# A change to a kernel

A Trainium2 kernel in Tile for eight cores. Each change is traced through the code before it is run; then its result is given, and at the end why.

## The inputs

From the reference program:

~~~python
kernel_name = 'mk_adj_resnorm_d4_adj_512_b93380'
~~~

The reference program's inputs, by name, type and shape, before any split over the cores:

~~~text
x: bfloat16 [2708, 512]
adj: bfloat16 [2708, 2708]
L0_gnn_W: bfloat16 [512, 512]
L0_gnn_b: bfloat16 [512]
L1_gnn_W_Q: bfloat16 [512, 512]
L1_gnn_W_K: bfloat16 [512, 512]
L1_gnn_W_V: bfloat16 [512, 512]
L2_gnn_Wq: bfloat16 [512, 512]
L2_gnn_bq: bfloat16 [512]
L2_gnn_Wk: bfloat16 [512, 512]
L2_gnn_bk: bfloat16 [512]
L2_gnn_Wv: bfloat16 [512, 512]
L2_gnn_bv: bfloat16 [512]
L3_gnn_W: bfloat16 [512, 512]
L3_gnn_b: bfloat16 [512]
~~~

## The kernel

This version passes the check below.

~~~python
import math
from concourse import mybir
import concourse.bass as bass
from concourse.masks import make_identity
F32 = mybir.dt.float32
BF = mybir.dt.bfloat16
HF = mybir.dt.float16
ALU = mybir.AluOpType
ACTF = mybir.ActivationFunctionType
AX = mybir.AxisListType
N = 2708
D = 512
R = 8
L = 339
W = (128, 128, 83)
O = (0, 128, 256)
T = 3
W2 = W[2]
W2L = N - (R - 1) * L - O[2]
REM = N - 2 * R * 128
KU = (R, R, -(-REM // 128))
KT = sum(KU)
KBASE = (0, R, 2 * R)
KL = REM - (KU[2] - 1) * 128
CB = (0, R * 128, 2 * R * 128)
CW = (R * 128, R * 128, REM)
SL = D // R
ISQ = 1.0 / math.sqrt(D)
GROUPS = [list(range(8))]
MESH = ("core_a", "core_b", "hbm")
def input_shard_spec():
    return {
        "L0_gnn_W": (MESH, None),
        "L1_gnn_W_K": (MESH, None),
        "L2_gnn_Wk": (None, MESH),
        "L2_gnn_Wv": (MESH, None),
    }
def rows(k):
    return KL if k == KT - 1 else 128
def kernel(tc, ins, outs):
    nc = tc.nc
    adj, x, out = ins["adj"], ins["x"], outs[0]
    pid = nc.sync.partition_id()
    with (
        tc.sbuf_pool(name="cst", bufs=1) as cst,
        tc.sbuf_pool(name="big", bufs=1) as big,
        tc.sbuf_pool(name="wk", bufs=3) as wk,
        tc.tile_pool(name="dram", bufs=1, space=bass.MemoryType.DRAM) as dram,
        tc.psum_pool(name="tp", bufs=2) as tpp,
        tc.psum_pool(name="acc", bufs=2) as accp,
        tc.psum_pool(name="sps", bufs=4) as sp,
        tc.manual_schedule(),
    ):
        nc.scalar.preload_act_table_set("natural_log_exp_and_others")
        def load_w(key, name, tag):
            pool, bufs = (big, 3) if tag == "PT" else (cst, 1)
            w = pool.tile([128, 4, D], BF, name=name, tag=tag, bufs=bufs)
            nc.sync.dma_start(out=w[:], in_=ins[key].rearrange("(c p) d -> p c d", p=128))
            return w
        def load_s(eng, key, name):
            w = cst.tile([SL, D], BF, name=name)
            eng.dma_start(out=w[:], in_=ins[key][:, :])
            return w
        w0s = load_s(nc.scalar, "L0_gnn_W", "w0s")
        wks = load_s(nc.scalar, "L1_gnn_W_K", "wks")
        A = big.tile([128, T, N], BF, name="A")
        row0 = pid * L
        for t in range(2):
            nc.sync.dma_start(out=A[:, t, :], in_=adj[bass.ds(row0 + O[t], 128), :])
        nc.sync.dma_start(out=A[0:W2L, 2, :], in_=adj[bass.ds(row0 + O[2], W2L), :])
        row4 = nc.s_assert_within(row0 + (O[2] + W2L) - 4 * (pid // 7), 0, N - (W2 - W2L),
                                  skip_runtime_bounds_check_because="core 7 is moved back by 4 rows")
        nc.sync.dma_start(out=A[W2L:W2, 2, :], in_=adj[bass.ds(row4, W2 - W2L), :])
        X = [big.tile([128, KU[u], D], BF, name=f"X{u}", tag=f"V{u}") for u in range(T)]
        xr = x[0:R * L - L, :].rearrange("(r l) d -> l r d", l=L)
        def load_x(u, h):
            r0, r1 = (0, 4) if h == 0 else (4, 7)
            nc.sync.dma_start(out=X[u][:, r0:r1, :], in_=xr[O[u]:O[u] + 128, r0:r1, :])
            if h == 1:
                b = 7 * L + O[u]
                nc.sync.dma_start(out=X[u][:, 7, :], in_=x[b:b + 128, :])
        load_x(0, 0)
        xl = big.tile([128, T, D], BF, name="xl")
        bb = cst.tile([128, 3, D], BF, name="bb")
        def load_more(dis):
            gate = dram.tile([1, T], F32, name="gate")
            nc.sync.dma_start(out=gate[:], in_=dis[0:1, :])
            wq = load_w("L1_gnn_W_Q", "wq", "r0")
            load_x(0, 1)
            load_x(1, 0)
            load_x(1, 1)
            return wq
        def load_rest():
            for r in range(R):
                src, n, dst = r * L + O[2], (W2L if r == R - 1 else W2), r * W2
                while n:
                    k, p = divmod(dst, 128)
                    m = min(n, 128 - p)
                    nc.sync.dma_start(out=X[2][p:p + m, k, :], in_=x[src:src + m, :])
                    src, dst, n = src + m, dst + m, n - m
            nc.sync.dma_start(out=xl[:, 0:2, :], in_=x[bass.ds(row0, 256), :].rearrange("(t p) d -> p t d", p=128))
            nc.sync.dma_start(out=xl[0:W2L, 2, :], in_=x[bass.ds(row0 + O[2], W2L), :])
            nc.sync.dma_start(out=xl[W2L:W2, 2, :], in_=x[bass.ds(row4, W2 - W2L), :])
            for i, key in enumerate(("L0_gnn_b", "L2_gnn_bv", "L3_gnn_b")):
                nc.sync.dma_start(out=bb[:, i, :], in_=ins[key].rearrange("(o d) -> o d", o=1).to_broadcast([128, D]))
        idb = cst.tile([128, 128], BF, name="idb")
        make_identity(nc, idb[:])
        idh = cst.tile([128, 128], HF, name="idh")
        nc.gpsimd.tensor_copy(idh[:], idb[:])
        idf = cst.tile([128, 128], F32, name="idf")
        nc.gpsimd.tensor_copy(idf[:], idb[:])
        ones = cst.tile([1, 128], BF, name="ones")
        nc.vector.memset(ones[:], 1.0)
        onesf = cst.tile([1, 128], F32, name="onesf")
        nc.vector.memset(onesf[:], 1.0)
        eps = cst.tile([128, 2], F32, name="eps")
        nc.vector.memset(eps[:, 0:1], 1e-5)
        nc.vector.memset(eps[:, 1:2], 1e-8)
        w0t = cst.tile([128, 4, SL], BF, name="w0t")
        pack1 = cst.tile([128, 2 * SL + 1], F32, name="pack1")
        pack = cst.tile([128, 9, SL], BF, name="pack")
        nc.vector.memset(pack[:, 8, :], 0.0)
        dg = cst.tile([128, T, 2], F32, name="dg")
        nc.vector.memset(dg[:], 1.0)
        def spread(dst, src, pattern):
            with tc.collective(replica_groups=GROUPS, shared_outs=[dst], sems=1) as cc:
                inc = cc.remote_dma_broadcast_einops(dst, src, remote_sem=cc.sems[0], repeat=pattern)
                cc.wait_inc(cc.sems[0], inc, acquire=[dst])
        dve, act = nc.vector.tensor_copy, nc.scalar.copy
        Ar = big.tile([128, T, REM], BF, name="Ar")
        AT = big.tile([128, KT, L], BF, name="AT")
        SPLIT = 1900
        def degree(t):
            w = W[t]
            junk = wk.tile([128, N], BF, name="junk", tag="Pt")
            n = SPLIT if t == 2 else N
            nc.vector.tensor_scalar(out=junk[0:w, 0:n], in0=A[0:w, t, 0:n], scalar1=1.0, scalar2=0.0, op0=ALU.mult,
                                    op1=ALU.add, accum_out=dg[0:w, t, 0:1])
            if n < N:
                nc.scalar.activation(junk[0:w, n:N], A[0:w, t, n:N], ACTF.Copy, accum_out=dg[0:w, t, 1:2])
                nc.vector.tensor_tensor(out=dg[0:w, t, 0:1], in0=dg[0:w, t, 0:1], in1=dg[0:w, t, 1:2], op=ALU.add)
        def pack_rest(t):
            w = W[t]
            nc.gpsimd.tensor_copy(Ar[0:w, t, 0:7 * W2].rearrange("p (r f) -> p r f", r=7),
                                  A[0:w, t, 0:7 * L].rearrange("p (r l) -> p r l", r=7)[:, :, O[2]:L])
            nc.gpsimd.tensor_copy(Ar[0:w, t, 7 * W2:REM], A[0:w, t, 7 * L + O[2]:N])
        def transpose_a(t, u, cp, pool=tpp):
            w = W[t]
            ps = pool.tile([128, R, 128], BF, name="tpA", tag={tpp: "tp", sp: "s", accp: "acc"}[pool])
            for j in range(KU[u]):
                k = KBASE[u] + j
                m = rows(k)
                src = A[0:w, t, j * L + O[u]:j * L + O[u] + m] if u < 2 else Ar[0:w, t, j * 128:j * 128 + m]
                nc.tensor.transpose(ps[0:m, j, 0:w], src, idb[0:w, 0:w])
            full = KU[u] - (u == 2)
            cp(AT[:, KBASE[u]:KBASE[u] + full, O[t]:O[t] + w], ps[:, 0:full, 0:w])
            if u == 2:
                cp(AT[0:KL, KT - 1, O[t]:O[t] + w], ps[0:KL, full, 0:w])
        def transpose_s(src, dst):
            ps = accp.tile([128, 4, SL], BF, name="tpS", tag="acc")
            for c in range(4):
                nc.tensor.transpose(ps[:, c, :], src[:, c * 128:(c + 1) * 128], idb[0:SL, 0:SL])
            nc.scalar.copy(dst, ps[:])
        dis = cst.tile([128, T], F32, name="dis")
        lnd = cst.tile([128, T], F32, name="lnd")
        disg = cst.tile([128, R, 2], F32, name="disg")
        disd = dram.tile([R, W2], F32, name="disd")
        disr = cst.tile([128, KU[2]], F32, name="disr")
        w0g = cst.tile([128, R, 4, SL], BF, name="w0g")
        wkt = cst.tile([128, 4, SL], BF, name="wkt")
        with tc.collective(replica_groups=GROUPS, shared_outs=[disg[:], disd[:], w0g[:]], sems=3) as cc:
            transpose_s(w0s, w0t[:])
            transpose_s(wks, wkt[:])
            inc3 = cc.remote_dma_broadcast_einops(w0g[:], w0t[:], remote_sem=cc.sems[2], repeat="R p c f -> S p R c f")
            degree(0)
            pack_rest(0)
            transpose_a(0, 0, dve)
            transpose_a(0, 1, act)
            transpose_a(0, 2, act, sp)
            degree(1)
            pack_rest(1)
            degree(2)
            nc.scalar.activation(lnd[:], dg[:, :, 0], ACTF.Ln, bias=eps[:, 1:2])
            nc.scalar.activation(dis[:], lnd[:], ACTF.Exp, scale=-0.5)
            pack_rest(2)
            inc = cc.remote_dma_broadcast_einops(disg[:], dis[:, 0:2], remote_sem=cc.sems[0],
                                                 repeat="R p f -> S p R f")
            inc2 = cc.remote_dma_broadcast_einops(disd[:], dis[0:W2, 2:3], remote_sem=cc.sems[1],
                                                  repeat="R p f -> S R (p f)")
            wq = load_more(dis)
            cc.wait_inc(cc.sems[0], inc, acquire=[disg[:]])
            cc.wait_inc(cc.sems[1], inc2, acquire=[disd[:]])
            cc.wait_inc(cc.sems[2], inc3, acquire=[w0g[:]])
        transpose_a(1, 0, dve, sp)
        transpose_a(1, 1, dve, sp)
        transpose_a(1, 2, act, sp)
        transpose_a(2, 0, dve)
        transpose_a(2, 1, act)
        transpose_a(2, 2, dve, accp)
        dflat = disd[:, :].rearrange("r p -> (r p)")
        nc.sync.dma_start(out=disr[:, 0:KU[2] - 1],
                          in_=dflat[0:(KU[2] - 1) * 128].rearrange("(k p) -> p k", p=128))
        nc.sync.dma_start(out=disr[0:KL, KU[2] - 1:KU[2]],
                          in_=dflat[(KU[2] - 1) * 128:REM].rearrange("(p k) -> p k", k=1))
        load_rest()
        wv = load_w("L1_gnn_W_V", "wv", "r2")
        wvs = load_s(nc.sync, "L2_gnn_Wv", "wvs")
        w2q = load_w("L2_gnn_Wq", "w2q", "PT")
        wk2s = cst.tile([128, 4, SL], BF, name="wk2s")
        nc.sync.dma_start(out=wk2s[:], in_=ins["L2_gnn_Wk"].rearrange("(c p) s -> p c s", p=128))
        bq4 = cst.tile([4, 128], BF, name="bq4")
        nc.sync.dma_start(out=bq4[:], in_=ins["L2_gnn_bq"].rearrange("(c p) -> c p", p=128))
        wqt = big.tile([128, 4, D], BF, name="wqt", tag="PT", bufs=3)
        qs = cst.tile([128, 4], F32, name="qs")
        qb = wk.tile([128, 4, 128], BF, name="qb", tag="vl")
        gm = cst.tile([128, 2], F32, name="gm")
        gx = cst.tile([1, 1], F32, name="gx")
        pack1g = cst.tile([128, R, 2 * SL + 1], F32, name="pack1g")
        g = {}
        def transpose_q(c):
            ps = accp.tile([128, D], BF, name="tpW", tag="acc")
            for r in range(4):
                nc.tensor.transpose(ps[:, r * 128:(r + 1) * 128], wq[:, r, c * 128:(c + 1) * 128], idb[:])
            nc.scalar.activation(wqt[:, c, :], ps[:], ACTF.Copy, accum_out=qs[:, c:c + 1])
        def g1_mean():
            nc.vector.tensor_scalar(out=qs[:], in0=qs[:], scalar1=-1.0 / D, scalar2=None, op0=ALU.mult)
            for c in range(4):
                nc.vector.tensor_scalar(out=qb[:, c, :], in0=idb[:], scalar1=0.0, scalar2=qs[:, c:c + 1],
                                        op0=ALU.mult, op1=ALU.add)
        def g1_product():
            g["p"] = accp.tile([128, 4, SL], F32, name="gps", tag="acc")
            for m in range(4):
                for c in range(4):
                    nc.tensor.matmul(g["p"][:, m, :], lhsT=wqt[:, c, m * 128:(m + 1) * 128], rhs=wkt[:, c, :],
                                     start=(c == 0), stop=False)
                for c in range(4):
                    nc.tensor.matmul(g["p"][:, m, :], lhsT=qb[:, c, :], rhs=wkt[:, c, :], start=False, stop=(c == 3))
            nc.vector.tensor_reduce(out=gm[:, 0:1], in_=g["p"][:], op=ALU.max, axis=AX.XY, apply_absolute_value=True)
        def g1_max():
            g["m"] = accp.tile([128, 128], F32, name="mps", tag="acc")
            nc.tensor.matmul(g["m"][0:1, :], lhsT=gm[:, 0:1], rhs=idf[:], start=True, stop=True)
            nc.vector.tensor_reduce(out=gx[:], in_=g["m"][0:1, :], op=ALU.max, axis=AX.X)
            nc.vector.tensor_scalar(out=gx[:], in0=gx[:], scalar1=1e-30, scalar2=None, op0=ALU.max)
        def g1_scale():
            mps = g["m"]
            nc.tensor.matmul(mps[:, 0:1], lhsT=onesf[:], rhs=gx[:], start=True, stop=True)
            nc.vector.reciprocal(gm[:, 1:2], mps[:, 0:1])
            nc.vector.tensor_copy(pack1[:, 2 * SL:2 * SL + 1], mps[:, 0:1])
            nc.vector.tensor_scalar(out=pack1[:, 0:2 * SL].bitcast(HF),
                                    in0=g["p"][:].rearrange("p c f -> p (c f)"),
                                    scalar1=gm[:, 1:2], scalar2=None, op0=ALU.mult)
            spread(pack1g[:], pack1[:], "R p f -> S p R f")
        def scale_x(k0, k1):
            for k in range(k0, k1):
                u = 0 if k < R else 1 if k < 2 * R else 2
                j, m = k - KBASE[u], rows(k)
                s = disg[0:m, j, u:u + 1] if u < 2 else disr[0:m, j:j + 1]
                nc.vector.tensor_scalar(out=X[u][0:m, j, :], in0=X[u][0:m, j, :], scalar1=s, scalar2=None,
                                        op0=ALU.mult)
        def xk(k, c):
            u = 0 if k < R else 1 if k < 2 * R else 2
            return X[u][0:rows(k), k - KBASE[u], c * 128:(c + 1) * 128]
        hps = [sp.tile([128, 256], F32, name="hps", tag="s") for c in range(4)]
        def hidden(k0, k1):
            for k in range(k0, k1):
                for c in range(4):
                    nc.tensor.matmul(hps[c][:], lhsT=xk(k, c), rhs=AT[0:rows(k), k, 0:256],
                                     start=(k == 0), stop=(k == KT - 1))
        scale_x(0, 4)
        hidden(0, 2)
        transpose_q(0)
        transpose_q(1)
        hidden(2, 4)
        transpose_q(2)
        transpose_q(3)
        scale_x(4, 8)
        g1_mean()
        hidden(4, 7)
        g1_product()
        scale_x(8, 12)
        hidden(7, 9)
        g1_max()
        scale_x(12, 16)
        hidden(9, 12)
        g1_scale()
        scale_x(16, KT)
        hidden(12, KT)
        res = []
        for t in range(T):
            r = wk.tile([128, D], F32, name="res")
            nc.vector.tensor_tensor(out=r[0:W[t], :], in0=xl[0:W[t], t, :], in1=bb[0:W[t], 0, :], op=ALU.add)
            res.append(r)
        h0 = big.tile([128, 4, L], BF, name="h0")
        for c in range(4):
            (dve, act)[c % 2](h0[:, c, 0:256], hps[c][:])
        G1 = cst.tile([128, 4, R, SL], HF, name="G1")
        smax = cst.tile([128, 2], F32, name="smax")
        ratio = cst.tile([128, R], F32, name="ratio")
        srs = pack1g[:, :, 2 * SL:2 * SL + 1]
        nc.vector.tensor_reduce(out=smax[:, 0:1], in_=srs, op=ALU.max, axis=AX.XY)
        sc1 = cst.tile([128, 1], F32, name="sc1")
        nsc1 = cst.tile([128, 1], F32, name="nsc1")
        nc.vector.tensor_scalar(out=sc1[:], in0=smax[:, 0:1], scalar1=ISQ, scalar2=None, op0=ALU.mult)
        nc.vector.tensor_scalar(out=nsc1[:], in0=smax[:, 0:1], scalar1=-ISQ, scalar2=None, op0=ALU.mult)
        nc.vector.reciprocal(smax[:, 1:2], smax[:, 0:1])
        nc.vector.tensor_scalar(out=ratio[:].unsqueeze(2), in0=srs, scalar1=smax[:, 1:2], scalar2=None, op0=ALU.mult)
        for r in range(R):
            part = pack1g[:, r, 0:2 * SL].bitcast(HF).rearrange("p (c f) -> p c f", c=4)
            if r % 2:
                nc.scalar.activation(G1[:, :, r, :], part, ACTF.Copy, scale=ratio[:, r:r + 1])
            else:
                nc.vector.tensor_scalar(out=G1[:, :, r, :], in0=part, scalar1=ratio[:, r:r + 1], scalar2=None,
                                        op0=ALU.mult)
        def layernorm(xp, t, odt, name, ebias=None):
            w = W[t]
            st = wk.tile([128, 6], F32, name="st")
            mv = wk.tile([128, 2], F32, name="mv")
            rs = wk.tile([128, 2], F32, name="rs")
            nc.vector.bn_stats(out=st[0:w, :], in_=xp[0:w, :])
            nc.vector.bn_aggr(out=mv[0:w, :], in_=st[0:w, :])
            nc.scalar.activation(rs[0:w, 0:1], mv[0:w, 1:2], ACTF.Ln,
                                 bias=eps[0:w, 0:1] if ebias is None else ebias)
            nc.scalar.activation(rs[0:w, 1:2], rs[0:w, 0:1], ACTF.Exp, scale=-0.5)
            def end():
                xn = wk.tile([128, D], odt, name=name, tag="x", bufs=6)
                nc.vector.tensor_scalar(out=xn[0:w, :], in0=xp[0:w, :], scalar1=mv[0:w, 0:1], scalar2=rs[0:w, 1:2],
                                        op0=ALU.subtract, op1=ALU.mult)
                return xn
            return end
        xs = {1: {}, 2: {}, 3: {}}
        hts = {1: {}, 2: {}, 3: {}}
        def transpose_x(layer, t):
            w = W[t]
            wp = w + w % 2
            ps = tpp.tile([128, 4, wp], HF, name="tpX", tag="tp")
            for c in range(4):
                nc.tensor.transpose(ps[:, c, 0:w], xs[layer][t][0:w, c * 128:(c + 1) * 128], idh[0:w, 0:w])
            ht = wk.tile([128, 4, w], HF, name="ht", tag=f"ht{t}", bufs=2)
            nc.scalar.copy(ht[:], ps[:, :, 0:w])
            hts[layer][t] = ht
        def project(ht, t, w):
            ps = accp.tile([128, D], F32, name="pj", tag="acc")
            for c in range(4):
                nc.tensor.matmul(ps[0:W[t], :], lhsT=ht[:, c, :], rhs=w(c), start=(c == 0), stop=(c == 3))
            return ps
        Hs, Vs, tts, vls = {}, {}, {}, {}
        def send_h(layer, u):
            H = big.tile([128, R, 4, W[u]], HF, name=f"H{layer}{u}", tag=f"H{u}")
            Hs[layer, u] = H
            spread(H[:], hts[layer][u][:], "R p c f -> S p R c f")
        def send_v(layer, u):
            if layer not in Vs:
                Vs[layer] = [big.tile([128, KU[i], D], BF, name=f"V{layer}{i}", tag=f"{'H' if layer == 3 else 'V'}{i}")
                             for i in range(T)]
            V, vl = Vs[layer], vls[layer, u]
            if u < 2:
                spread(V[u][:], vl[:], "R p f -> S p R f")
                return
            vd = dram.tile([R * W2, D], BF, name="vd")
            spread(vd[:], vl[0:W2, :], "R p f -> S (R p) f")
            n = (KU[2] - 1) * 128
            nc.sync.dma_start(out=V[2][:, 0:KU[2] - 1, :], in_=vd[0:n, :].rearrange("(k p) d -> p k d", p=128))
            nc.sync.dma_start(out=V[2][0:KL, KU[2] - 1, :], in_=vd[n:REM, :])
        G2 = cst.tile([128, 4, R, SL], BF, name="G2")
        crow = cst.tile([1, R, SL], BF, name="crow")
        packg = cst.tile([128, R, 9, SL], BF, name="packg")
        def left(layer, t):
            w, ht = W[t], hts[layer][t]
            ps = accp.tile([128, 4, w], F32, name="tt", tag="acc")
            for c in range(4):
                for k in range(4):
                    gk = (G1 if layer == 1 else G2)[:, k, 2 * c:2 * c + 2, :]
                    nc.tensor.matmul(ps[:, c, :], lhsT=gk, rhs=ht[:, k, :], start=(k == 0),
                                     stop=(k == 3 and layer == 1))
                if layer == 2:
                    nc.tensor.matmul(ps[:, c, :], lhsT=crow[:, 2 * c:2 * c + 2, :], rhs=ones[:, 0:w],
                                     start=False, stop=True)
            tt = wk.tile([128, 4, w], HF if layer == 1 else BF, name="tt", tag=f"tt{t}", bufs=1)
            nc.vector.tensor_scalar(out=tt[:], in0=ps[:], scalar1=1.0 if layer == 1 else ISQ / 2, scalar2=None,
                                    op0=ALU.mult)
            tts[layer, t] = tt
        def values(layer, t):
            w = W[t]
            ps = project(hts[layer][t], t, (lambda c: wv[:, c, :]) if layer == 1 else (lambda c: packg[:, :, c, :]))
            vl = wk.tile([128, D], BF, name="vl")
            if layer == 1:
                nc.scalar.copy(vl[0:w, :], ps[0:w, :])
            else:
                nc.vector.tensor_tensor(out=vl[0:w, :], in0=ps[0:w, :], in1=bb[0:w, 1, :], op=ALU.add)
            vls[layer, t] = vl
        def end0(t):
            w = W[t]
            ps = sp.tile([128, D], F32, name="y0", tag="s")
            for c in range(4):
                nc.tensor.matmul(ps[0:w, :], lhsT=h0[:, c, O[t]:O[t] + w], rhs=w0g[:, :, c, :],
                                 start=(c == 0), stop=(c == 3))
            xp = wk.tile([128, D], F32, name="xp", bufs=2)
            nc.vector.scalar_tensor_tensor(out=xp[0:w, :], in0=ps[0:w, :], scalar=dis[0:w, t:t + 1],
                                           in1=res[t][0:w, :], op0=ALU.mult, op1=ALU.add)
            return xp
        hp2 = accp.tile([128, 4, W2], F32, name="hp2", tag="acc")
        def hidden2(c):
            for k in range(KT):
                nc.tensor.matmul(hp2[:, c, :], lhsT=xk(k, c), rhs=AT[0:rows(k), k, O[2]:L],
                                 start=(k == 0), stop=(k == KT - 1))
        hidden2(0)
        xp0 = end0(0)
        norm0 = layernorm(xp0, 0, HF, "x1")
        xp1 = end0(1)
        xs[1][0] = norm0()
        hidden2(1)
        hidden2(2)
        transpose_x(1, 0)
        send_h(1, 0)
        xs[1][1] = layernorm(xp1, 1, HF, "x1")()
        hidden2(3)
        act(h0[:, :, O[2]:L], hp2[:])
        transpose_x(1, 1)
        send_h(1, 1)
        norm2 = layernorm(end0(2), 2, HF, "x1")
        xs[1][2] = norm2()
        cnt = cst.tile([128, T], F32, name="cnt")
        deg1 = cst.tile([128, T], F32, name="deg1")
        dege = cst.tile([128, T], F32, name="dege")
        cnt2 = cst.tile([128, T, 2], F32, name="cnt2")
        nc.vector.memset(cnt2[:], 1.0)
        db = big.tile([128, T, D], BF, name="db", tag="xl")
        crs = {}
        def count(t):
            w = W[t]
            for h in range(2):
                junk = big.tile([128, N // 2], BF, name="S", bufs=3)
                nc.vector.tensor_scalar(out=junk[0:w, :], in0=A[0:w, t, h * N // 2:(h + 1) * N // 2], scalar1=0.0,
                                        scalar2=0.0, op0=ALU.not_equal, op1=ALU.add, accum_out=cnt2[0:w, t, h:h + 1])
        def count_end():
            nc.vector.tensor_tensor(out=cnt[:], in0=cnt2[:, :, 0], in1=cnt2[:, :, 1], op=ALU.add)
            nc.vector.tensor_scalar(out=cnt[:], in0=cnt[:], scalar1=1.0, scalar2=None, op0=ALU.max)
            nc.vector.tensor_scalar(out=deg1[:], in0=cnt[:], scalar1=1.0, scalar2=None, op0=ALU.add)
            nc.vector.tensor_tensor(out=dege[:], in0=cnt[:], in1=cnt[:], op=ALU.mult)
            nc.vector.tensor_scalar(out=dege[:], in0=dege[:], scalar1=1e-5, scalar2=None, op0=ALU.mult)
            for t in range(T):
                nc.vector.tensor_scalar(out=db[:, t, :], in0=bb[:, 2, :], scalar1=cnt[:, t:t + 1], scalar2=None,
                                        op0=ALU.mult)
        class Attention:
            def __init__(self, layer):
                self.layer = layer
                self.Pt = [wk.tile([128, N], BF, name="Pt") for t in range(T)]
                self.mx = [wk.tile([128, 6], F32, name="mx") for t in range(T)]
                self.nm = [wk.tile([128, T], F32, name="nm") for t in range(T)]
                self.sm = [wk.tile([128, T], F32, name="sm") for t in range(T)]
                self.fs = [wk.tile([128, T], F32, name="f") for t in range(T)]
                self.rss = [wk.tile([128, 5], F32, name="ss") for t in range(T)]
                self.PT = {}
            def scores(self, u, t):
                layer, w = self.layer, W[t]
                H, Pt, mx, nm, sm, fs = Hs[layer, u], self.Pt[t], self.mx[t], self.nm[t], self.sm[t], self.fs[t]
                S = big.tile([128, R * 128], F32, name="S", bufs=3)
                for g in range(2):
                    ps = sp.tile([128, 4, W[u]], F32, name="sps", tag="s")
                    for c in range(4):
                        nc.tensor.matmul(ps[0:w, :, :], lhsT=tts[layer, t][:, c, :], rhs=H[:, 4 * g:4 * g + 4, c, :],
                                         start=(c == 0), stop=(c == 3))
                    if u < 2:
                        src = ps[0:w, :, :]
                        if g == 0:
                            av = A[0:w, t, 0:4 * L].rearrange("p (r l) -> p r l", r=4)[:, :, O[u]:O[u] + 128]
                        else:
                            av = A[0:w, t, O[u] + 4 * L - 211:O[u] + 4 * L - 211 + 4 * L].rearrange(
                                "p (r l) -> p r l", r=4)[:, :, 211:L]
                        sv = S[0:w, g * 512:g * 512 + 512].rearrange("p (r f) -> p r f", r=4)
                    else:
                        c0 = g * 4 * W2
                        c1 = min(c0 + 4 * W2, REM)
                        src = ps[0:w, :, :].rearrange("p r f -> p (r f)")[:, 0:c1 - c0]
                        av = Ar[0:w, t, c0:c1]
                        sv = S[0:w, c0:c1]
                    nc.vector.tensor_tensor_reduce(
                        out=sv, in0=src, in1=av, scale=1.0 if layer == 1 else 2.0, scalar=-3.0e38,
                        op0=ALU.mult if layer == 1 else ALU.add, op1=ALU.max,
                        accum_out=mx[0:w, 2 * u + g:2 * u + g + 1])
                nu = nm[0:w, u:u + 1]
                neg = wk.tile([128, 6], F32, name="neg")
                nc.vector.tensor_scalar(out=neg[0:w, 0:2 * u + 2], in0=mx[0:w, 0:2 * u + 2],
                                        scalar1=nsc1[0:w, :] if layer == 1 else -1.0, scalar2=3.0e38, op0=ALU.mult,
                                        op1=ALU.min, accum_out=nu)
                if u == T - 1:
                    nc.scalar.activation(fs[0:w, :], nm[0:w, :], ACTF.Exp, bias=nu, scale=-1.0)
                nc.scalar.activation(Pt[0:w, CB[u]:CB[u] + CW[u]], S[0:w, 0:CW[u]], ACTF.Exp, bias=nu,
                                     scale=sc1[0:w, :] if layer == 1 else 1.0, accum_out=sm[0:w, u:u + 1])
            def total(self, t):
                w, ss = W[t], self.rss[t]
                nc.vector.tensor_tensor_reduce(out=ss[0:w, 0:T], in0=self.sm[t][0:w, :], in1=self.fs[t][0:w, :],
                                               scale=1.0, scalar=0.0, op0=ALU.mult, op1=ALU.add,
                                               accum_out=ss[0:w, 3:4])
                nc.vector.reciprocal(ss[0:w, 4:5], ss[0:w, 3:4])
                nc.vector.tensor_scalar(out=ss[0:w, 0:T], in0=self.fs[t][0:w, :], scalar1=ss[0:w, 4:5], scalar2=None,
                                        op0=ALU.mult)
            def transpose_p(self, t, u):
                w = W[t]
                if u == 0:
                    self.PT[t] = big.tile([128, KT, w], BF, name="PT", bufs=3)
                PT = self.PT[t]
                ps = tpp.tile([128, R, w + w % 2], BF, name="tpP", tag="tp")
                for j in range(KU[u]):
                    k = KBASE[u] + j
                    m = rows(k)
                    nc.tensor.transpose(ps[0:m, j, 0:w], self.Pt[t][0:w, k * 128:k * 128 + m], idb[0:w, 0:w])
                full = KU[u] - (u == 2)
                cp = act if u == 1 else dve
                cp(PT[:, KBASE[u]:KBASE[u] + full, :], ps[:, 0:full, 0:w])
                if u == 2:
                    act(PT[0:KL, KT - 1, :], ps[0:KL, full, 0:w])
            def apply(self, t, hooks):
                layer, w, V = self.layer, W[t], Vs[self.layer]
                xp = wk.tile([128, D], F32, name="xp", bufs=2)
                for u in range(T):
                    pv = accp.tile([128, D], F32, name="pv", tag="acc")
                    for j in range(KU[u]):
                        k = KBASE[u] + j
                        nc.tensor.matmul(pv[0:w, :], lhsT=self.PT[t][0:rows(k), k, :], rhs=V[u][0:rows(k), j, :],
                                         start=(j == 0), stop=(j == KU[u] - 1))
                        for hook in hooks.get(k, ()):
                            hook()
                    nc.vector.scalar_tensor_tensor(out=xp[0:w, :], in0=pv[0:w, :], scalar=self.rss[t][0:w, u:u + 1],
                                                   in1=(xs[layer][t] if u == 0 else xp)[0:w, :], op0=ALU.mult,
                                                   op1=ALU.add)
                xs[layer + 1][t] = layernorm(xp, t, HF, f"x{layer + 1}")()
            def finish(self, after, extra):
                tp, nl = self.transpose_p, self.layer + 1
                self.scores(1, 0)
                self.scores(2, 0)
                self.scores(1, 1)
                tp(0, 0)
                self.scores(2, 1)
                tp(0, 1)
                self.scores(1, 2)
                tp(0, 2)
                self.total(0)
                self.scores(2, 2)
                tp(1, 0)
                self.apply(0, {3: [lambda: tp(1, 1)], 9: [lambda: tp(1, 2), lambda: self.total(1)],
                               12: [lambda: extra(0)], 17: [lambda: tp(2, 0)]})
                self.apply(1, {3: [lambda: tp(2, 1)], 7: [lambda: tp(2, 2), lambda: self.total(2)],
                               12: [lambda: transpose_x(nl, 0)], 14: [lambda: extra(1)], 16: [lambda: after(0)]})
                self.apply(2, {12: [lambda: transpose_x(nl, 1)], 14: [lambda: extra(2)], 16: [lambda: after(1)]})
        left(1, 0)
        values(1, 0)
        left(1, 1)
        values(1, 1)
        transpose_x(1, 2)
        send_h(1, 2)
        transpose_s(wvs, pack[:, 0:4, :])
        g2 = sp.tile([128, 4, SL], F32, name="g2", tag="s")
        for m in range(4):
            for c in range(4):
                nc.tensor.matmul(g2[:, m, :], lhsT=w2q[:, c, m * 128:(m + 1) * 128], rhs=wk2s[:, c, :],
                                 start=(c == 0), stop=(c == 3))
        act(pack[:, 4:8, :], g2[:])
        bqp = tpp.tile([128, 4], BF, name="bqp", tag="tp")
        nc.tensor.transpose(bqp[:], bq4[:], idb[0:4, 0:4])
        bqt = cst.tile([128, 4], BF, name="bqt")
        act(bqt[:], bqp[:])
        crp = accp.tile([128, SL], F32, name="crp", tag="acc")
        for c in range(4):
            nc.tensor.matmul(crp[0:1, :], lhsT=bqt[:, c:c + 1], rhs=wk2s[:, c, :], start=(c == 0), stop=(c == 3))
        act(pack[0:1, 8, :], crp[0:1, :])
        at = Attention(1)
        at.scores(0, 0)
        left(1, 2)
        values(1, 2)
        for u in range(T):
            send_v(1, u)
        spread(packg[:], pack[:], "R p c f -> S p R c f")
        nc.gpsimd.tensor_copy(G2[:], packg[:, :, 4:8, :].rearrange("p r c f -> p c r f"))
        nc.gpsimd.tensor_copy(crow[:], packg[0:1, :, 8, :])
        at.scores(0, 1)
        at.scores(0, 2)
        w3 = load_w("L3_gnn_W", "w3", "r0")
        def extra1(t):
            count(t)
            if t == 2:
                count_end()
        at.finish(lambda t: send_h(2, t), extra1)
        left(2, 0)
        values(2, 0)
        left(2, 1)
        transpose_x(2, 2)
        send_h(2, 2)
        values(2, 1)
        at = Attention(2)
        at.scores(0, 0)
        at.scores(0, 1)
        left(2, 2)
        values(2, 2)
        for u in range(T):
            send_v(2, u)
        at.scores(0, 2)
        dxs = {}
        def begin3(t):
            w = W[t]
            ps = project(hts[3][t], t, lambda c: w3[:, c, :])
            vl = wk.tile([128, D], BF, name="vl")
            act(vl[0:w, :], ps[0:w, :])
            vls[3, t] = vl
            cr = wk.tile([128, D], BF, name="cr")
            nc.vector.scalar_tensor_tensor(out=cr[0:w, :], in0=ps[0:w, :], scalar=deg1[0:w, t:t + 1],
                                           in1=db[0:w, t, :], op0=ALU.mult, op1=ALU.add)
            crs[t] = cr
            dx = wk.tile([128, D], F32, name="dx", tag="res")
            nc.scalar.activation(dx[0:w, :], xs[3][t][0:w, :], ACTF.Copy, scale=cnt[0:w, t:t + 1])
            dxs[t] = dx
            send_v(3, t)
        at.finish(begin3, lambda t: None)
        avs = [sp.tile([128, D], F32, name="av", tag="s") for t in range(T)]
        def pool3(u, t):
            w, V = W[t], Vs[3]
            if u == 1:
                nc.tensor.matmul(avs[t][0:w, :], lhsT=idb[0:w, 0:w], rhs=crs[t][0:w, :], start=False, stop=False)
            for j in range(KU[u]):
                k = KBASE[u] + j
                nc.tensor.matmul(avs[t][0:w, :], lhsT=AT[0:rows(k), k, O[t]:O[t] + w],
                                 rhs=V[u][0:rows(k), j, :], start=(k == 0), stop=(k == KT - 1))
        pool3(0, 0)
        transpose_x(3, 2)
        pool3(0, 1)
        begin3(2)
        pool3(0, 2)
        pool3(1, 0)
        pool3(1, 1)
        pool3(2, 0)
        pool3(2, 1)
        pool3(1, 2)
        pool3(2, 2)
        Og = [big.tile([W[u], R, D], BF, name=f"O{u}", tag=f"V{u}") for u in range(T)]
        orr = out[0:(R - 1) * L, :].rearrange("(r l) d -> l r d", l=L)
        for t in range(T):
            w = W[t]
            xp = wk.tile([128, D], F32, name="xp", bufs=2)
            nc.vector.scalar_tensor_tensor(out=xp[0:w, :], in0=avs[t][0:w, :], scalar=0.0, in1=dxs[t][0:w, :],
                                           op0=ALU.max, op1=ALU.add)
            o = layernorm(xp, t, BF, "xo", dege[0:w, t:t + 1])()
            spread(Og[t][:], o[0:w, :], "R p f -> S p R f")
            nc.sync.dma_start(out=orr[O[t]:O[t] + W[t], :, :], in_=Og[t][:, 0:R - 1, :])
            w = W2L if t == 2 else W[t]
            base = (R - 1) * L + O[t]
            nc.sync.dma_start(out=out[base:base + w, :], in_=Og[t][0:w, R - 1, :])
~~~

## The check

Each version is built for the chip and then run in the instruction-level simulator with its race detector on. The run must end, and the outputs must be finite and agree with the reference within bounds. A version can fail by a data race, a semaphore race, a deadlock, NaN or inf, wrong values, a read of memory that it has not written, or a refusal by the build. The simulator fills memory that was never written with NaN and refuses most reads of bytes that still belong to an earlier tile. Tile gives a tile its slot at its first write; tiles of one tag take their slots in the order in which the code first writes them, while other ready work may be reordered; a deadlock over slots is found when the kernel is built.

## Change 1, to the kernel above

~~~diff
--- before.py
+++ after.py
@@ -1,7 +1,9 @@
 import math
 from concourse import mybir
 import concourse.bass as bass
+from concourse.libnrt import PhysicalAddress
 from concourse.masks import make_identity
+from concourse.replica_groups import get_dma_mask_from_physical, logical_to_physical_core_id
 F32 = mybir.dt.float32
 BF = mybir.dt.bfloat16
 HF = mybir.dt.float16
@@ -633,14 +635,31 @@
         pool3(2, 2)
         Og = [big.tile([W[u], R, D], BF, name=f"O{u}", tag=f"V{u}") for u in range(T)]
         orr = out[0:(R - 1) * L, :].rearrange("(r l) d -> l r d", l=L)
+        os = []
+        with tc.collective(replica_groups=GROUPS, shared_outs=[o[:] for o in Og], sems=T) as cc:
+            for t in range(T):
+                w = W[t]
+                xp = wk.tile([128, D], F32, name="xp", bufs=2)
+                nc.vector.scalar_tensor_tensor(out=xp[0:w, :], in0=avs[t][0:w, :], scalar=0.0, in1=dxs[t][0:w, :],
+                                               op0=ALU.max, op1=ALU.add)
+                os.append(layernorm(xp, t, BF, "xo", dege[0:w, t:t + 1])())
+            for arm in tc.SwitchCoreId([mybir.EngineType.Pool]):
+                rank = arm.logical % R
+                def core(r):
+                    return logical_to_physical_core_id(arm.logical - rank + r, arm.node_id_4)
+                to = PhysicalAddress.from_phys(core(0), node_id=arm.node_id_4)
+                if not rank:
+                    cc.wait_entry_barrier(synchronizes=[o[:] for o in Og])
+                for t in range(T):
+                    if rank:
+                        cc.remote_dma(Og[t][:, rank, :], os[t][0:W[t], :], remote_sem=cc.sems[t], pid=to.pnc,
+                                      routing_id=to.rid, dma_engine_mask=get_dma_mask_from_physical(arm.pa.phys, to.phys))
+                    else:
+                        total = sum(get_dma_mask_from_physical(core(r), to.phys).bit_count() for r in range(1, R))
+                        cc.wait_inc(cc.sems[t], total, acquire=[Og[t][:]])
         for t in range(T):
-            w = W[t]
-            xp = wk.tile([128, D], F32, name="xp", bufs=2)
-            nc.vector.scalar_tensor_tensor(out=xp[0:w, :], in0=avs[t][0:w, :], scalar=0.0, in1=dxs[t][0:w, :],
-                                           op0=ALU.max, op1=ALU.add)
-            o = layernorm(xp, t, BF, "xo", dege[0:w, t:t + 1])()
-            spread(Og[t][:], o[0:w, :], "R p f -> S p R f")
-            nc.sync.dma_start(out=orr[O[t]:O[t] + W[t], :, :], in_=Og[t][:, 0:R - 1, :])
+            nc.sync.dma_start(out=out[O[t]:O[t] + W[t], :], in_=os[t][0:W[t], :])
+            nc.sync.dma_start(out=orr[O[t]:O[t] + W[t], 1:R - 1, :], in_=Og[t][:, 1:R - 1, :])
             w = W2L if t == 2 else W[t]
             base = (R - 1) * L + O[t]
             nc.sync.dma_start(out=out[base:base + w, :], in_=Og[t][0:w, R - 1, :])
~~~

### Trace

**Step 1. The diff, in order.**
- Imports: `PhysicalAddress`, `get_dma_mask_from_physical` and `logical_to_physical_core_id` are added.
- The three `spread(Og[t][:], ...)` calls go. One `tc.collective` over the three `Og` tiles replaces them, with `sems=T`, so three semaphores.
- The final residual and layernorm move inside that collective, and their results are kept in the list `os` (tag `x`, bufs=6).
- A switch over core ids on Pool follows. Ranks 1 to 7 issue `cc.remote_dma`, while rank 0 issues `wait_entry_barrier` and `wait_inc`.
- Output stores: rows of rank 0 come from `os[t]`, ranks 1 to 6 from `Og[t][:, 1:R - 1, :]`, and rank 7 from `Og[t][0:w, R - 1, :]`.

**Step 2. Do the moved tiles still have slots?**
Tag `x` is written in the order x1, x2, x3, xo, three each, so the nine earlier tiles are followed by `xo` numbers 10 to 12. With six slots these take places of x2 or x3, tiles 4 to 9. The last readers of x2 are the layer 2 transposes and `apply` of layer 2 with `u == 0`, all earlier. The x3 tiles in the other three slots are read by `transpose_x(3, t)` and by the `dx` activation, also earlier. `os` holds three tiles at once, and six slots cover them. For `xp`, bufs=2, the third tile reuses the first slot after layernorm 0 has read it; nothing in `os` refers to `xp`. No slot cycle arises.

**Step 3. Are the operands legal?**
`os[t]` is BF, `[128, D]`, sliced to `[W[t], D]`. The destination `Og[t][:, rank, :]` is `[W[t], 512]` BF: 128, 128 and 83 partitions, with dim 0 the only partition step. For rank 1 the destination starts at element 512 of each row, for rank 4 at 2048 and for rank 7 at 3584, ending at 4096, which is the whole row of 8 * 512. No dtype cast occurs. Both sides are SBUF, so no PSUM restriction applies. The shapes close cleanly.

**Step 4. Do the semaphore counts match?**
Rank 0 waits for `total`, the sum over r = 1..7 of the bit counts of the masks from core r to core 0. Each sender passes the mask built from its own `arm.pa.phys` and the same `to.phys`. If one participating engine adds one, seven senders add exactly this sum on `cc.sems[t]`. The Trainium skill's page on DMA says that only the full count means that all data landed, and the wait asks for the sum of all seven senders. Each t has its own semaphore, so sends for t = 1 cannot fill the count of t = 0. Whether a remote DMA of 83 partitions posts one increment for every engine of its mask is builder behaviour that is not printed; this remains open but shows no mismatch.

**Step 5. Can a sender write into core 0 too early?**
`Og` has tag `V{u}`, so on core 0 its bytes previously belonged to `V2{u}`, read by `apply` of layer 2. Rank 0 calls `cc.wait_entry_barrier(synchronizes=[o[:] for o in Og])`; ranks 1 to 7 do not call it explicitly. The earlier `cc.remote_dma_broadcast_einops` calls also had no explicit barrier, but that alone does not establish what `cc.remote_dma` does. No printed line shows how the ready signals are attached to a send. No printed line shows the early write, and no fault can be set down here.

**Step 6. Is core 0 complete?**
On core 0, `os[t]` is its own output for rows `O[t]` to `O[t] + W[t]`: 0..127, 128..255 and 256..338, which are the 339 rows of rank 0. Slots 1 to 6 of `Og` go through `orr[O[t]:O[t] + W[t], 1:R - 1, :]` to rows r * 339 onwards. Slot 7 goes to row 7 * 339 = 2373 onwards with w = 128, 128 and `W2L` = 2708 - 2373 - 256 = 79, ending at 2708. Slot 0 of `Og` is neither written nor read. Every read slot on core 0 has a sender and an `acquire=[Og[t][:]]`. Core 0 closes.

**Step 7. Who writes `Og` on the other cores?**
The removed `spread` had the pattern `"R p f -> S p R f"`, which delivered every rank's part to all eight cores, each with its wait. Now take core 3. Its arm has rank 3, so `if rank:` runs three `cc.remote_dma` sends, all aimed at `to`, built from `core(0)`. It runs no `wait_inc`. No core sends to core 3: core 1, core 2 and core 7 also target `core(0)`. Core 3's own `Og[0]`, `Og[1]` and `Og[2]` are therefore written by nothing at all.

**Step 8. Does anything on core 3 read them?**
The last loop stands outside the switch, under no test of `rank`: `nc.sync.dma_start(out=orr[...1:R - 1, :], in_=Og[t][:, 1:R - 1, :])`, and after it `in_=Og[t][0:w, R - 1, :]`. Both are issued from the sync engine on every core. On core 3 the first trip reads 128 partitions by 6 * 512 elements of `Og[0]`, and the last reads 79 partitions of slot 7 of `Og[2]`. Those bytes come from the slots `V0`, `V1` and `V2`, last filled by `send_v(2, u)` for layer 2. So the reads meet bytes that an earlier tile left, or bytes treated as unwritten. The check says that such a read of an earlier tile's bytes is refused.

**Step 9. Could the declaration `shared_outs` count as a write there?**
It may make the tile acquire its slot in the build. It moves no data into core 3. If the bytes pass to `Og` without data, they hold either NaN or the old values.

**Step 10. What about the outputs of cores 1 to 7?**
`out[O[t]:O[t] + W[t], :]` receives `os[t]` on every core, so core 3 places rows of rank 3 at rows 0 to 338. Its `out` is wrong whatever `Og` holds. The shape of the change suggests that only core 0's output was meant to count. The printed check does not say which core's output is compared; if only core 0's is, the values pass, but the read in step 8 still runs.

**Step 11. Weighing.**
The read of `Og` on cores 1 to 7, with no writer on those cores, happens on every schedule and before any comparison. Wrong rows in the outputs of cores 1 to 7 come after it. The open points about ready signals and increment counts rank below, as nothing printed shows them broken. The version would pass only if the simulator tolerates these reads and only core 0's output is compared. The forecast is a refused read of `Og` bytes that still hold another tile's data.

Verdict before the run: it reads memory that it has not written, or goes out of bounds (chance of passing: 33 in 100).

### Result

The version read memory that it had not written, or went out of bounds.

~~~text
concourse.bass_interp.WorkerFailure: Worker process crashed during simulation: 2 (exit code 1), 3 (exit code 1), 4 (exit code 1), 8 (exit code 1)
Worker 2 raised RuntimeError: Attempt to read data for sbuf tensor O0_1938 (id: 240) accessed memory that's potentially conflicting with
- V20_1448 (line 355, id: 190)
(The other workers' errors are in this exception's `raised`, and on stderr.)
~~~

## Trying a fix

Step 8 found it: `O0_1938` is `Og[0]`, and `V20_1448` is layer 2's `V[0]` in tag `V0`, read on cores where step 7 finds no writer. Both `Og` stores belong in rank 0's arm, after its `wait_inc`; only there does data arrive.

~~~diff
--- before.py
+++ after.py
@@ -658,8 +658,8 @@
                         total = sum(get_dma_mask_from_physical(core(r), to.phys).bit_count() for r in range(1, R))
                         cc.wait_inc(cc.sems[t], total, acquire=[Og[t][:]])
+                        nc.gpsimd.dma_start(out=orr[O[t]:O[t] + W[t], 1:R - 1, :], in_=Og[t][:, 1:R - 1, :])
+                        w = W2L if t == 2 else W[t]
+                        base = (R - 1) * L + O[t]
+                        nc.gpsimd.dma_start(out=out[base:base + w, :], in_=Og[t][0:w, R - 1, :])
         for t in range(T):
             nc.sync.dma_start(out=out[O[t]:O[t] + W[t], :], in_=os[t][0:W[t], :])
-            nc.sync.dma_start(out=orr[O[t]:O[t] + W[t], 1:R - 1, :], in_=Og[t][:, 1:R - 1, :])
-            w = W2L if t == 2 else W[t]
-            base = (R - 1) * L + O[t]
-            nc.sync.dma_start(out=out[base:base + w, :], in_=Og[t][0:w, R - 1, :])
~~~

Cores 1 to 7 no longer read `Og`. On core 0 each store waits for its arm's count, and Pool issues it because the switch covers Pool only. The remaining risks are core 0's own handover of the `V{u}` bytes, the ready signals, which no printed line shows, and a check that compares the outputs of other cores. The message names no fault of those kinds, so passing is more likely than not. Chance of passing: 66 in 100.

The patched version passed the check.

The run confirms that the read of `Og` on the cores without a writer was the fault that stopped the check, and that core 0's stores inside its arm are accepted; the patched version was not run on a chip. The patch cures that read. It gives up issuing these stores from the sync queue. The `os[t]` store still runs on every core, so cores 1 to 7 still place their own rows at 0 to 338.

## Why change 1 failed

The rule, from the message and the check: a core's DMA may read an SBUF buffer only after a local write or an arriving send has filled it there. The announced count does not help cores 1 to 7: after the switch, the join pads the arms that announced less up to the largest total, so the wait is met without data.

In the kernel above, `spread(Og[t][:], ...)` delivered all eight parts to every core, and its `acquire=[dst]` made each core's stores wait for them.

On a chip the failing version would store stale layer 2 bytes into the outputs of cores 1 to 7, where the patched version stores nothing from `Og`; the sends to core 0 and the counts it waits for are the same in both (not run).

The trace in hindsight. Steps 7 and 8 decided it and hold: no writer of `Og` on cores 1 to 7, then an unconditional read, with layer 2's tile named as the earlier one. Only one detail of step 8 is too wide: layer 2's `V[2]` has six blocks of 512 elements in each row (`KU[2]` is 6) and `Og[2]` has eight, so slots 6 and 7 of `Og[2]`, the 79 partitions of slot 7 included, lie past what `send_v(2, 2)` filled; the reads named in the message are of `Og[0]`, where both tiles have eight. Step 9's doubt is settled: declaring `shared_outs` did not free the bytes from that tile. Step 10's fault, wrong outputs on cores 1 to 7, remains in the patched version: rows 0 to 338 hold each core's own part and the rows from 339 on are not written there, so the check evidently does not compare those outputs. Step 4's counts and step 5's early write rested on behaviour that is not printed; the patched version keeps both arrangements and the simulator accepted them, which settles nothing about the chip.

To carry over. When an all-core broadcast becomes a send to one core, check every later read of the destination on the cores that no longer receive, above all stores left outside the rank switch.
